# A change to a kernel

A Trainium2 kernel in raw Bass. Each change is traced through the code before it is run; then its result is given, and at the end why.

## The inputs

From the reference program:

~~~python
kernel_name = 'mk_prb_d4_jaxref_r8_6595e9'
~~~

The reference program's inputs, by name, type and shape:

~~~text
L0_attn_z: float32 [8, 256, 128]
L0_attn_wq: float32 [128, 64]
L0_attn_wk: float32 [128, 64]
L0_attn_wv: float32 [128, 64]
L0_attn_fcq_w: float32 [64, 1024]
L0_attn_fcq_b: float32 [1024]
L0_attn_fck_w: float32 [64, 1024]
L0_attn_fck_b: float32 [1024]
L0_attn_fcv_w: float32 [64, 1024]
L0_attn_fcv_b: float32 [1024]
L0_attn_fco_w: float32 [1024, 128]
L0_attn_fco_b: float32 [128]
L0_ffn_ln_g: float32 [128]
L0_ffn_ln_b: float32 [128]
L0_ffn_w_qkv_l: float32 [128, 1536]
L0_ffn_w_out_l: float32 [512, 128]
L0_ffn_null_q: float32 [128]
L0_ffn_rt_q: float32 [1, 128]
L0_ffn_rt_kv: float32 [1, 128]
L0_ffn_rms_g: float32 [128]
L0_ffn_w_q_h: float32 [128, 512]
L0_ffn_w_kv_h: float32 [128, 8, 128]
L0_ffn_null_kv: float32 [2, 8, 64]
L0_ffn_w_out_h: float32 [512, 128]
L1_attn_Wq: float32 [256, 128]
L1_attn_Wk: float32 [256, 128]
L1_attn_Wv: float32 [1024, 128]
L1_attn_Wk_enc: float32 [256, 128]
L1_attn_Wv_enc: float32 [1024, 128]
L1_attn_Wout: float32 [128, 1024]
L1_ffn_w_router: float32 [8, 128]
L1_ffn_w1: float32 [8, 128, 176]
L1_ffn_w2: float32 [8, 176, 128]
L1_ffn_w3: float32 [8, 128, 176]
L2_attn_w_qkv: float32 [384, 128]
L2_attn_w_proj: float32 [128, 128]
L2_attn_b_proj: float32 [128]
L2_ffn_Wr: float32 [128, 8]
L2_ffn_W1: float32 [8, 128, 512]
L2_ffn_W2: float32 [8, 512, 128]
L3_attn_W_in: float32 [512, 128]
L3_attn_conv_w: float32 [256, 1, 4]
L3_attn_conv_b: float32 [256]
L3_attn_W_x: float32 [33, 256]
L3_attn_A_log: float32 [256, 16]
L3_attn_D_param: float32 [256]
L3_attn_W_dt: float32 [256, 1]
L3_attn_b_dt: float32 [256]
L3_attn_W_out: float32 [128, 256]
L3_ffn_qweights: int32 [6, 128, 128]
L3_ffn_scales: float32 [6, 128, 8]
L3_ffn_biases: float32 [6, 128]
L3_ffn_lora_a: float32 [6, 32, 128]
L3_ffn_lora_b: float32 [6, 128, 32]
L3_ffn_ln_gamma: float32 [3, 128]
L3_ffn_ln_beta: float32 [3, 128]
~~~

## The kernel

This version passes the check below. Parts that the changes do not touch are left out, as marked.

~~~python
from contextlib import ExitStack, contextmanager
import numpy as np
import concourse.bass as bass
from concourse import mybir
F32 = mybir.dt.float32
I32 = mybir.dt.int32
BF16 = mybir.dt.bfloat16
ALU = mybir.AluOpType
ACT = mybir.ActivationFunctionType
AXX = mybir.AxisListType.X
BATCH, SEQ, DIM = 8, 256, 128
P = 128
TOKENS = BATCH * SEQ
TILES = TOKENS // P
SUB = SEQ // P
CHUNK = 512
CHUNKS = TOKENS // CHUNK
# ... lines 18 to 36 left out
L3_IN, L3_N, L3_CONV = 256, 16, 4
L3_DC = L3_IN // P
L3_R, L3_GROUP, L3_LIN = 32, 16, 6
PARTS, PART_ROWS = 3, 32
SPREAD_K = PARTS * PART_ROWS
# ... lines 42 to 45 left out
def signals(nc, *names):
    with ExitStack() as held:
        sems = {n: held.enter_context(nc.semaphore(n)) for n in names}
        yield Names(**sems)
        for s in sems.values():
            nc.sync.sem_clear(s)
        nc.all_engine_barrier()
# ... lines 53 to 63 left out
def layer_norm_stage(nc, k, loads=(), first=None):
    with signals(nc, "x_loaded", "weights_loaded", "dve_step", "moments_ready", "rstd_ready", "tile_normed", "group_turned", "group_saved") as s:
        with nc.Block() as block:
            @block.sync
            def _(sp):
                if first is not None:
                    sp.dma_start(k.x[:, :, :], first).then_inc(s.x_loaded, 16)
                    sp.dma_start(k.ident[:, :], k.dram["ident"]).then_inc(s.x_loaded, 16)
                for dst, src in loads:
                    sp.dma_start(dst, src).then_inc(s.weights_loaded, 16)
                if loads:
                    sp.wait_ge(s.weights_loaded, 16 * len(loads))
            @block.vector
            def _(dve):
                step = Steps(dve, s.dve_step)
                if first is not None:
                    dve.wait_ge(s.x_loaded, 32)
                for t in range(TILES):
                    step.add(nc.vector.bn_stats(k.stats[:, t, :], k.x[:, t, :]))
                step.wait()
                for t in range(TILES):
                    step.add(nc.vector.bn_aggr(k.moments[:, t, :], k.stats[:, t, :]))
                step.wait()
                step.add(nc.vector.tensor_scalar(k.rstd[:, :], k.moments[:, :, 1], LN_EPS, None, ALU.add))
                step.wait()
                nc.vector.reciprocal(k.rstd[:, :], k.rstd[:, :]).then_inc(s.moments_ready, 1)
                dve.wait_ge(s.rstd_ready, 1)
                for t in range(TILES):
                    nc.vector.tensor_scalar(k.xn[:, t, :], k.x[:, t, :], k.moments[:, t, 0:1], k.rstd[:, t:t + 1],
                                            ALU.subtract, ALU.mult).then_inc(s.tile_normed, 1)
            @block.tensor
            def _(pe):
                if first is not None:
                    pe.wait_ge(s.x_loaded, 32)
                for g in range(CHUNKS):
                    pe.wait_ge(s.tile_normed, CT * (g + 1))
                    if g >= 2:
                        pe.wait_ge(s.group_saved, g - 1)
                    for j in range(CT):
                        last = nc.tensor.transpose(bank(k, g % 2)[:, P * j:P * (j + 1)], k.xn[:, CT * g + j, :], k.ident[:, :])
                    last.then_inc(s.group_turned, 1)
            @block.scalar
            def _(act):
                act.wait_ge(s.moments_ready, 1)
                nc.scalar.activation(k.rstd[:, :], k.rstd[:, :], ACT.Sqrt).then_inc(s.rstd_ready, 1)
                for g in range(CHUNKS):
                    act.wait_ge(s.group_turned, g + 1)
                    nc.scalar.activation(k.xnT[:, CHUNK * g:CHUNK * (g + 1)], bank(k, g % 2)[:, :], ACT.Copy).then_inc(s.group_saved, 1)
def layer0_prepare_stage(nc, k, w):
    with signals(nc, "dve_step", "moments_ready", "factors_ready", "light_normed", "rms_normed", "turned", "saved", "logits_made", "logits_saved", "route_dve", "route_act",
                 "fused_made", "fused_saved", "nullw_made", "act_step", "pool_step", "scaled", "values_turned", "values_saved",
                 "folded", "folded_saved", "bias_made", "bias_summed", "bias_added", "mask_cast", "null_weighted") as s:
        with nc.Block() as block:
# ... lines 117 to 172 left out
            def _(act):
# ... lines 174 to 191 left out
                nc.scalar.activation(w.null_out[0:8, :], bank(k, 4)[0:8, 0:P], ACT.Copy).then_inc(s.act_step, 1)
                nc.scalar.activation(w.qkbias[:, 0, :], w.qkbias[:, 0, :], ACT.Copy, scale=HD ** -0.5).then_inc(s.act_step, 1)
                nc.scalar.preload_act_table_set("natural_log_exp_and_others")
                for i in range(1, DESCENTS - BATCH * DESCENTS_PER_SEQ):
# ... lines 196 to 200 left out
            def _(pool):
                nc.gpsimd.memset(w.null_out[:, :], 0.0).then_inc(s.pool_step, 1)
                nc.gpsimd.memset(k.null_probsT[:, :], 0.0).then_inc(s.pool_step, 1)
                for weights in (w.qkv_l, w.qkv_h):
                    nc.gpsimd.tensor_scalar(weights[:, 0, :], weights[:, 0, :], HD ** -0.5, None, ALU.mult).then_inc(s.scaled, 1)
                nc.gpsimd.tensor_copy(k.window_rows[:, :], k.window_f32[:, 0:P]).then_inc(s.mask_cast, 1)
                nc.gpsimd.tensor_copy(k.window_cols[:, :], k.window_f32[:, P:P + 2 * SEQ]).then_inc(s.mask_cast, 1)
                pool.wait_ge(s.bias_summed, 1)
                nc.gpsimd.tensor_tensor(k.x[:, :, :], k.x[:, :, :], w.obias[:, :].unsqueeze(1).to_broadcast([P, TILES, P]), ALU.add)\
                    .then_inc(s.bias_added, 1)
            @block.tensor
            def _(pe):
# ... lines 213 to 223 left out
                for b in range(BATCH):
                    last = nc.tensor.matmul(bank(k, 7)[0:16, 0:SEQ], w.route_tokens[:, b, :], k.xnT[:, SEQ * b:SEQ * (b + 1)],
                                            start=(b == 0), stop=(b == BATCH - 1))
# ... lines 227 to 230 left out
                for o in range(PAIRS):
                    last = nc.tensor.matmul(bank(k, 6)[:, 0:P], w.vbias[:, o:o + 1].to_broadcast([P, P]), w.wo[:, o, :],
# ... lines 233 to 260 left out
SEQS = BATCH
def pair_jobs(ffn):
    before, early, late = [], [[] for _ in range(SEQS * PAIRS + 4)], [[] for _ in range(SEQS * PAIRS + 4)]
# ... lines 264 to 273 left out
def pair_attention_stage(nc, k, b, c):
    ffn = c.kind == "l0ffn"
# ... lines 276 to 278 left out
    before, early, late = pair_jobs(ffn)
# ... lines 280 to 285 left out
        what, _, i = job
# ... lines 287 to 301 left out
    with signals(nc, "x_copied", "job_made", "act_saved_job", "dve_saved_job", "scores_ready", "negmax_ready", "key_max_ready", "probs_ready", "null_args",
# ... lines 303 to 308 left out
        with nc.Block() as block:
            @block.gpsimd
            def _(pool):
                def copy_inputs(q):
                    if q >= 2:
                        wait_made(pool, last_input_job(q - 2))
                    cols = slice(q * SEQ, (q + 1) * SEQ)
                    for i, src in enumerate((c.w.xlT, c.w.xrT) if ffn else (k.xnT,)):
                        nc.gpsimd.tensor_copy(k.xb[:, q % 2, i, :], src[:, cols]).then_inc(s.x_copied, 1)
                copy_inputs(0)
                copy_inputs(1)
                for q in range(SEQS):
                    if q + 2 < SEQS:
                        copy_inputs(q + 2)
# ... lines 323 to 421 left out
            def _(act):
                def do(job):
# ... lines 424 to 427 left out
                    if what == "values":
                        n = SUB * q + i // 2
                        ins = nc.scalar.activation(k.values[:, q % 2, i // 2, CHUNK:2 * CHUNK], jb[:, :], ACT.Copy, scale=k.route_w[:, 2, n:n + 1])
                    else:
                        ins = nc.scalar.activation(k.null_probsT[0:8, :], jb[0:8, 0:SEQ], ACT.Copy)
# ... lines 433 to 445 left out
                def save_turned(u):
                    if u >= PAIR_TBUF:
                        act.wait_ge(s.values_weighed, u - PAIR_TBUF + 1)
                    for j in range(2):
                        act.wait_ge(s.turned, 2 * u + j + 1)
                        nc.scalar.activation(k.probsT[:, 2 * (u % PAIR_TBUF) + j, :, :].rearrange("p a n -> p (a n)"), k.psum[TA + j][:, :], ACT.Copy)\
                            .then_inc(s.turned_saved, 1)
                def save_out(u):
                    act.wait_ge(s.values_weighed, u + 1)
                    nc.scalar.activation(k.outT[:, u // PAIRS % 2, u % PAIRS, :], k.psum[OB][:, 0:SEQ], ACT.Copy).then_inc(s.out_saved, 1)
# ... lines 456 to 580 left out
def route_stage(nc, k, w):
    with signals(nc, "dve_step", "scored", "exped", "weighted", "sent", "spread", "turned", "cols_saved") as s:
        with nc.Block() as block:
            @block.vector
            def _(dve):
# ... lines 586 to 598 left out
                for b in range(BATCH):
# ... lines 600 to 617 left out
                step.add(nc.vector.tensor_tensor(selected.rearrange("p (b t) -> p b t", t=SUB), selected.rearrange("p (b t) -> p b t", t=SUB),
                                                 by_token[:, 0:BATCH, :], ALU.mult))
                step.add(nc.vector.tensor_copy(k.route_w[:, 2, :].rearrange("p (b t) -> p b t", t=SUB), by_token[:, BATCH:2 * BATCH, :]))
            @block.scalar
            def _(act):
                act.wait_ge(s.scored, 1)
                nc.scalar.activation(k.route_exp[:, :], k.logits[:, :], ACT.Exp).then_inc(s.exped, 1)
            @block.sync
            def _(sp):
                sp.wait_ge(s.scored, 1)
                sp.dma_start(k.scratch, k.logits[0:BATCH, :]).then_inc(s.sent, 16)
                sp.wait_ge(s.sent, 16)
                sp.dma_start(w.scores_all[:, :, :].rearrange("p b n -> p (b n)"),
                             k.scratch.rearrange("b n -> (b n)").partition_broadcast(P)).then_inc(s.spread, 16)
            @block.tensor
            def _(pe):
                pe.wait_ge(s.scored, 1)
                for t in range(SUB):
                    nc.tensor.transpose(k.psum[0][:, 16 * t:16 * (t + 1)], k.logits[:, P * t:P * (t + 1)], k.ident[0:16, 0:16])
                pe.wait_ge(s.weighted, 1)
                for t in range(SUB):
                    last = nc.tensor.transpose(k.psum[0][:, 16 * (SUB + t):16 * (SUB + t + 1)], k.route_arg[:, P * t:P * (t + 1)],
                                               k.ident[0:16, 0:16])
                last.then_inc(s.turned, 1)
def narrow_jobs():
    pre, early, late = [[[] for _ in range(QUADS * BATCH + 9)] for _ in range(3)]
    before = [("straight", 0, 0), ("swapped", 0, 0), ("straight", 0, 1), ("swapped", 0, 1)]
    for q in range(BATCH):
# ... lines 646 to 653 left out
    for q in range(1, BATCH + 3):
        early[QUADS * q].append(("values_output", q, 0))
    return before, pre, early, late
def narrow_attention_stage(nc, k, w):
    N = QUADS * BATCH
# ... lines 659 to 661 left out
    before, pre, early, late = narrow_jobs()
    order = before + [job for g in steps for job in pre[g] + early[g] + late[g]]
    number = {job: i for i, job in enumerate(order)}
    uses = [(kind, g - after) for g in steps for kind, after in (("scores", 0), ("turned", T_AFTER)) if 0 <= g - after < N]
# ... lines 666 to 679 left out
    with signals(nc, "job_made", "job_saved", "query_ready", "sum_ready", "keys_ready", "scores_ready", "max_taken",
# ... lines 681 to 685 left out
        with nc.Block() as block:
            @block.gpsimd
            def _(pool):
                nc.gpsimd.memset(k.row_max[:, :, :, :, :], 0.0).then_inc(s.ones_set, 1)
                nc.gpsimd.memset(w.padded_values[:, :, :, :, L2_D:L2_D + 1], 1.0).then_inc(s.ones_set, 1)
                for m in range(2 * BATCH):
                    q, i = m // 2, m % 2
                    if m == 2:
                        nc.gpsimd.tensor_tensor(k.x[:, :, :], k.x[:, :, :], w.obias[:, :].unsqueeze(1).to_broadcast([P, TILES, P]), ALU.add)\
                            .then_inc(s.bias_added, 1)
                    wait_saved(pool, ("swapped", q, i))
                    if q >= 2:
                        pool.wait_ge(s.scores_ready, QUADS * (q - 1))
                        wait_saved(pool, ("max_turn", q - 2, 0))
                    nc.gpsimd.tensor_tensor(k.query[:, q % 2, i, :], k.rot_a[:, m % 2, 0, :], k.rot_b[:, m % 2, 0, :], ALU.add).then_inc(s.query_ready, 1)
                    nc.gpsimd.tensor_tensor(k.key_sum[:, m % 2, :], k.rot_a[:, m % 2, 1, :], k.rot_b[:, m % 2, 1, :], ALU.add).then_inc(s.sum_ready, 1)
                    if q >= 3:
                        pool.wait_ge(s.turned_ready, QUADS * (q - 2))
                    pool.wait_ge(s.sum_ready, m + 1)
                    for one in range(2):
                        nc.gpsimd.tensor_scalar(k.masked_keys[:, q % 3, 2 * i + one, :], k.key_sum[:, m % 2, :], w.head_rows[:, one:one + 1],
                                                w.head_rows[:, 2 + one:3 + one], ALU.mult, ALU.add).then_inc(s.keys_ready, 1)
            @block.tensor
            def _(pe):
                def do(job):
# ... lines 711 to 733 left out
                    else:
                        if q <= BATCH:
# ... lines 736 to 743 left out
                def wait_banks(use):
                    n = use_of[use]
                    for back, half in ((1, 0), (2, 1)):
                        if n >= back:
                            kind, g = uses[n - back]
                            pe.wait_ge(s.max_taken if kind == "scores" else s.probs_ready, 2 * g + half + 1)
# ... lines 750 to 800 left out
            def _(act):
# ... lines 802 to 808 left out
                def save_out(g):
# ... lines 810 to 813 left out
                    nc.scalar.activation(k.outT[:, q % 2, n, :], k.psum[OB][:, 0:SEQ], ACT.Copy).then_inc(s.out_saved, 1)
# ... lines 815 to 822 left out
            def _(dve):
                def do(job):
# ... lines 825 to 839 left out
                    elif what == "out_turn":
# ... lines 841 to 846 left out
                        ins = nc.vector.tensor_tensor(k.mix[:, i, :].rearrange("p (g j d) -> p g j d", g=QUADS, d=L2_D), turned[:, :, :, 0:L2_D],
                                                      k.quad_recip[:, i, :, :].unsqueeze(3).to_broadcast([P, QUADS, 4, L2_D]), ALU.mult)
                    elif what == "y_turn":
                        ins = nc.vector.tensor_copy(k.yT[:, 0, :], jb[:, 0:SEQ])
                    else:
                        if q <= BATCH:
# ... lines 853 to 883 left out
def taylor_jobs():
    N = QUADS * BATCH
    slots = [[[] for _ in range(N + 4)] for _ in range(3)]
    first = [("query_keys", 0, 0), ("enc_keys", 0, 0), ("query_keys", 0, 1)]
    for q in range(BATCH):
# ... lines 889 to 900 left out
def taylor_attention_stage(nc, k, w):
    N = QUADS * BATCH
# ... lines 903 to 907 left out
    before, slots = taylor_jobs()
# ... lines 909 to 921 left out
    with signals(nc, "job_made", "act_saved_job", "dve_saved_job", "scores_ready", "squared", "kernel_ready", "weighed", "product_saved", "norm_ready", "recip_ready",
# ... lines 923 to 927 left out
        with nc.Block() as block:
            @block.gpsimd
            def _(pool):
                low, high = slice(0, L1_ENC), slice(L1_ENC, P)
                nc.gpsimd.memset(w.values1[:, :, :, :, HD:V1], 1.0).then_inc(s.background, 1)
                for n, (rows, cols, value) in enumerate(((low, slice(HD, V1), 1.0), (high, slice(V1 + HD, 2 * V1), 1.0), (low, slice(V1, 2 * V1), 0.0),
                                                         (high, slice(0, V1), 0.0))):
                    pool.wait_ge(s.background, n + 1)
                    nc.gpsimd.memset(w.v_enc[rows, :, :, cols], value).then_inc(s.background, 1)
# ... lines 937 to 1027 left out
            def _(act):
                def do(job):
# ... lines 1030 to 1034 left out
                    if what == "values":
# ... lines 1036 to 1038 left out
                        ins = nc.scalar.activation(w.values1[:, q % 2, t, PAIRS * half:PAIRS * (half + 1), 0:HD], jb[:, :].rearrange("p (h d) -> p h d", d=HD),
                                                   ACT.Copy)
                    elif what == "enc_values":
                        nc.scalar.activation(w.v_enc[0:L1_ENC, q % 2, :, 0:HD], jb[0:L1_ENC, :].rearrange("p (o d) -> p o d", d=HD), ACT.Copy)
                        ins = nc.scalar.activation(w.v_enc[L1_ENC:P, q % 2, :, V1:V1 + HD], jb[L1_ENC:P, :].rearrange("p (o d) -> p o d", d=HD), ACT.Copy)
                    else:
                        if q >= 2 and i == 0:
                            wait_made(act, ("output", q - 2, 0))
                        ins = nc.scalar.activation(k.outT[:, q % 2, 2 * i:2 * i + 2, :].rearrange("p o n -> p (o n)"), jb[:, :], ACT.Copy)
# ... lines 1048 to 1056 left out
                def save_product(g, c):
# ... lines 1058 to 1061 left out
                    nc.scalar.activation(w.product[:, c, :], ob[:, 0:4 * V1], ACT.Copy).then_inc(s.product_saved, 1)
# ... lines 1063 to 1073 left out
            def _(dve):
# ... lines 1075 to 1094 left out
                def finish_kernel(g):
                    for c in range(2):
                        dve.wait_ge(s.squared, 3 * g + c + 1)
                        A = w.kernel[:, g % 2, 2 * c:2 * c + 2, :]
                        nc.vector.scalar_tensor_tensor(A, A, 1.0, w.causal[:, :].unsqueeze(1).to_broadcast([P, 2, WIDE]), ALU.add, ALU.mult)\
# ... lines 1100 to 1103 left out
                def normalise(g, c):
# ... lines 1105 to 1113 left out
                    nc.vector.tensor_tensor(w.y[:, g % 2, c, :, :].rearrange("p t (j d) -> p t j d", j=2), parts[:, :, :, 0:HD],
                                            w.recip[:, n % 2, :, :].unsqueeze(3).to_broadcast([P, SUB, 2, HD]), ALU.mult).then_inc(s.normed, 1)
# ... lines 1116 to 1130 left out
def gate_stage(nc, k, w_router, renormalise, zeros=(), picks=None):
    E = 8
    with signals(nc, "logits_made", "centred", "exped", "dve_step", "gated", "turned", "saved", "picks_made", "pool_step") as s:
        with nc.Block() as block:
            @block.gpsimd
            def _(pool):
                nc.gpsimd.memset(k.gate_split[:, :, :, :], 0.0).then_inc(s.pool_step, 1)
                for z in zeros:
                    nc.gpsimd.memset(z, 0.0)
                if picks is not None:
                    nc.gpsimd.tensor_copy(picks[0], picks[1])
            @block.tensor
            def _(pe):
                for t in range(TILES):
                    last = nc.tensor.matmul(k.psum[0][:, E * t:E * (t + 1)], k.xnT[:, P * t:P * (t + 1)], w_router, start=True, stop=True)
                last.then_inc(s.logits_made, 1)
                pe.wait_ge(s.gated, 1)
                for g in range(CHUNKS):
                    for j in range(CT):
                        last = nc.tensor.transpose(k.psum[1 + g][0:SPREAD_K, P * j:P * (j + 1)],
                                                   k.gate_split[:, CT * g + j, :, :].rearrange("p a e -> p (a e)"), k.ident[:, :])
                    last.then_inc(s.turned, 1)
            @block.scalar
            def _(act):
                act.wait_ge(s.centred, 1)
                nc.scalar.activation(k.gate[:, :, :], k.gate[:, :, :], ACT.Exp).then_inc(s.exped, 1)
                for g in range(CHUNKS):
                    act.wait_ge(s.turned, g + 1)
                    nc.scalar.activation(k.row_parts[:, CHUNK * g:CHUNK * (g + 1)], k.psum[1 + g][0:SPREAD_K, :], ACT.Copy).then_inc(s.saved, 1)
            @block.vector
            def _(dve):
                step = Steps(dve, s.dve_step)
                logits = k.psum[0][:, 0:E * TILES].rearrange("p (t e) -> p t e", e=E)
                per_tile = k.gate_sum[:, :].unsqueeze(2).to_broadcast([P, TILES, E])
# ... lines 1165 to 1176 left out
                for j in range(E):
                    rival = k.gate[:, :, j:j + 1]
                    if j > 0:
                        step.add(nc.vector.tensor_tensor(k.gate_cmp[:, j, :, 0:j], rival.to_broadcast([P, TILES, j]), k.gate[:, :, 0:j], ALU.is_gt))
                    if j < E - 1:
                        step.add(nc.vector.tensor_tensor(k.gate_cmp[:, j, :, j + 1:E], rival.to_broadcast([P, TILES, E - 1 - j]),
# ... lines 1183 to 1217 left out
def swiglu_experts_stage(nc, k, c, w):
    HB = 3
    with signals(nc, "up_ready", "silu_ready", "product_ready", "hidden_ready", "down_done", "y_made", "y_saved", "y_turned", "x_added") as s:
        with nc.Block() as block:
            @block.tensor
            def _(pe):
                xs, gs = k.xnT[:, bass.ds(c * CHUNK, CHUNK)], k.row_parts[:, bass.ds(c * CHUNK, CHUNK)]
                for i in range(L1_HC + 1):
                    if i < L1_HC:
                        if i >= 2:
                            pe.wait_ge(s.hidden_ready, i - 1)
                        cols = slice(P * i, P * (i + 1))
                        nc.tensor.matmul(k.psum[i % 2][:, :], w.w1[:, cols], xs, start=True, stop=True)
                        nc.tensor.matmul(k.psum[2 + i % 2][:, :], w.w3[:, cols], xs, start=True, stop=True)
                        nc.tensor.matmul(k.psum[4 + i % 2][:, :], w.expert_of[:, cols], gs, start=True, stop=True).then_inc(s.up_ready, 1)
                    if i >= 1:
                        pe.wait_ge(s.hidden_ready, i)
                        last = nc.tensor.matmul(k.psum[6][:, :], w.w2[:, i - 1, :], w.hidden[:, (i - 1) % HB, :], start=(i == 1),
                                                stop=(i == L1_HC))
                        last.then_inc(s.down_done, 1)
                finish_chunk_pe(nc, k, pe, s)
            @block.scalar
            def _(act):
                for i in range(L1_HC):
                    act.wait_ge(s.up_ready, i + 1)
                    if i >= 2:
                        act.wait_ge(s.product_ready, i - 1)
                    nc.scalar.activation(w.silu[:, i % 2, :], k.psum[i % 2][:, :], ACT.Silu).then_inc(s.silu_ready, 1)
                act.wait_ge(s.down_done, L1_HC)
                nc.scalar.activation(k.y_chunk[:, :], k.psum[6][:, :], ACT.Copy).then_inc(s.y_saved, 1)
            @block.vector
            def _(dve):
                for i in range(L1_HC):
                    dve.wait_ge(s.silu_ready, i + 1)
                    if i >= HB:
                        dve.wait_ge(s.down_done, i - HB + 1)
                    hid = w.hidden[:, i % HB, :]
                    nc.vector.tensor_tensor(hid, w.silu[:, i % 2, :], k.psum[2 + i % 2][:, :], ALU.mult).then_inc(s.product_ready, 1)
                    dve.wait_ge(s.product_ready, i + 1)
                    nc.vector.tensor_tensor(hid, hid, k.psum[4 + i % 2][:, :], ALU.mult).then_inc(s.hidden_ready, 1)
                finish_chunk_dve(nc, k, dve, s, c)
def relu_experts_stage(nc, k, c, w):
    HB, UB, STEPS = 3, 4, L2_E * L2_FC
    with signals(nc, "gate_made", "gate_saved", "up_ready", "hidden_ready", "down_done", "y_saved", "y_turned", "x_added") as s:
        with nc.Block() as block:
            @block.tensor
            def _(pe):
                xs, gs = k.xnT[:, bass.ds(c * CHUNK, CHUNK)], k.row_parts[:, bass.ds(c * CHUNK, CHUNK)]
                def spread(e):
                    if e >= 2:
                        pe.wait_ge(s.gate_saved, e - 1)
                    nc.tensor.matmul(k.psum[4 + e % 2][:, :], k.pick_row[0:SPREAD_K, e:e + 1].to_broadcast([SPREAD_K, P]), gs, start=True, stop=True)\
                        .then_inc(s.gate_made, 1)
                spread(0)
                for i in range(STEPS + 2):
                    if i < STEPS:
# ... lines 1274 to 1278 left out
                    if i >= 2:
                        j = i - 2
                        pe.wait_ge(s.hidden_ready, j + 1)
                        nc.tensor.matmul(k.psum[6][:, :], w.w2[:, j, :], w.hidden[:, j % HB, :], start=(j == 0), stop=(j == STEPS - 1))\
# ... lines 1283 to 1285 left out
            def _(act):
                for e in range(L2_E):
                    act.wait_ge(s.gate_made, e + 1)
                    if e >= 2:
                        act.wait_ge(s.hidden_ready, L2_FC * (e - 1))
                    nc.scalar.activation(w.gate_all[:, e % 2, :], k.psum[4 + e % 2][:, :], ACT.Copy).then_inc(s.gate_saved, 1)
                act.wait_ge(s.down_done, STEPS)
                nc.scalar.activation(k.y_chunk[:, :], k.psum[6][:, :], ACT.Copy).then_inc(s.y_saved, 1)
            @block.vector
            def _(dve):
                for i in range(STEPS):
                    dve.wait_ge(s.up_ready, i + 1)
                    dve.wait_ge(s.gate_saved, i // L2_FC + 1)
                    if i >= HB:
                        dve.wait_ge(s.down_done, i - HB + 1)
                    nc.vector.scalar_tensor_tensor(w.hidden[:, i % HB, :], k.psum[i % UB][:, :], 0.0, w.gate_all[:, i // L2_FC % 2, :],
                                                   ALU.max, ALU.mult).then_inc(s.hidden_ready, 1)
                finish_chunk_dve(nc, k, dve, s, c)
L3_RING = 4
# ... lines 1305 to 1314 stand in the diff
                nc.gpsimd.memset(w.projT[:, :], 0.0).then_inc(s.cleared, 1)
                nc.gpsimd.memset(w.decay[:, :, :, 0:1], 0.0).then_inc(s.cleared, 1)
            @block.tensor
            def _(pe):
                n = 0
                for m in range(2 * L3_DC):
                    for g in range(CHUNKS):
# ... lines 1322 to 1335 left out
                pe.wait_ge(s.linear_saved, 2)
                for g in range(CHUNKS):
                    for m in range(L3_DC):
                        last = nc.tensor.matmul(k.psum[g][0:SPREAD_K + 1, :], w.w_x[:, m, :], w.xs[:, m, CHUNK * g:CHUNK * (g + 1)],
                                                start=(m == 0), stop=(m == L3_DC - 1))
                    last.then_inc(s.proj_made, 1)
                for t in range(TILES):
                    for m in range(L3_DC):
                        last = nc.tensor.matmul(k.psum[7][:, L3_N * t:L3_N * (t + 1)], w.xs[:, m, P * t:P * (t + 1)], w.w_x[:, m, 0:L3_N],
                                                start=(m == 0), stop=(m == L3_DC - 1))
                last.then_inc(s.b_made, 1)
                pe.wait_ge(s.proj_saved, CHUNKS)
                for m in range(L3_DC):
                    if m == 1:
                        pe.wait_ge(s.parts_cut, CHUNKS)
                    for g in range(CHUNKS):
                        if m == 0 and g == CHUNKS - 1:
                            pe.wait_ge(s.b_saved, 1)
                        last = nc.tensor.matmul(k.psum[4 * (1 - m) + g][:, :], w.w_dt[:, m, :], w.projT[:, CHUNK * g:CHUNK * (g + 1)], start=True, stop=True)
                    last.then_inc(s.dt_made, 1)
            @block.scalar
            def _(act):
                n = 0
                for m in range(2 * L3_DC):
                    for g in range(CHUNKS):
                        act.wait_ge(s.in_made, n + 1)
                        seqs = slice(2 * g, 2 * g + 2)
                        if m < L3_DC:
                            last = nc.scalar.activation(w.padded[:, m, seqs, L3_CONV - 1:], k.psum[n % 4][:, :].rearrange("p (b n) -> p b n", b=2), ACT.Copy)
# ... lines 1365 to 1372 left out
                for i in range(2):
                    width = (4, 2)[i]
                    nc.scalar.activation(w.linearT[:, 4 * i:4 * i + width, :].rearrange("p l n -> p (l n)"), k.psum[6 + i][:, 0:P * width], ACT.Copy)\
                        .then_inc(s.linear_saved, 1)
                act.wait_ge(s.cleared, 2)
                for g in range(CHUNKS):
                    act.wait_ge(s.proj_made, g + 1)
                    nc.scalar.activation(w.projT[0:SPREAD_K + 1, CHUNK * g:CHUNK * (g + 1)], k.psum[g][0:SPREAD_K + 1, :], ACT.Copy)\
                        .then_inc(s.proj_saved, 1)
                    nc.scalar.activation(k.row_parts[:, CHUNK * g:CHUNK * (g + 1)], k.psum[g][0:SPREAD_K, :], ACT.Copy).then_inc(s.parts_cut, 1)
                act.wait_ge(s.rest_left, 1)
                for part in (second, third):
                    nc.scalar.activation(k.row_parts[part, :], rest[part, :], ACT.Copy).then_inc(s.parts_cut, 1)
# ... lines 1386 to 1394 left out
            def _(dve):
# ... lines 1396 to 1399 left out
                step.add(nc.vector.tensor_tensor(grouped, grouped, w.scales[:, :].unsqueeze(2).to_broadcast([P, L3_LIN * P // L3_GROUP, L3_GROUP]),
# ... lines 1401 to 1408 left out
                for m in range(L3_DC):
                    dve.wait_ge(s.in_saved, CHUNKS * (m + 1))
                    out = w.xs[:, m, :].rearrange("p (b n) -> p b n", b=BATCH)
# ... lines 1412 to 1419 left out
                dve.wait_ge(s.b_made, 1)
                nc.vector.tensor_copy(w.b_cols[:, :, :].rearrange("p t n -> p (t n)"), k.psum[7][:, 0:L3_N * TILES]).then_inc(s.b_saved, 1)
                dve.wait_ge(s.parts_cut, CHUNKS)
                nc.vector.tensor_tensor(rest, w.projT[0:SPREAD_K, :], k.row_parts[:, :], ALU.subtract).then_inc(s.rest_left, 1)
# ... lines 1424 to 1430 left out
                nc.vector.tensor_tensor(k.row_parts[third, :], rest[third, :], k.row_parts[third, :], ALU.subtract)
# ... lines 1432 to 1440 left out
def dve_units(u):
    return sum(turns_weighted_by_dve(i) for i in range(u))
def pool_units(u):
    return u - dve_units(u)
def ssm_scan_stage(nc, k, w):
    STEPS = CHUNKS * L3_N
    UNITS = STEPS * L3_DC
# ... lines 1448 to 1458 stand in the diff
                    if q == 0:
                        pass
                    elif q >= 2:
                        pe.wait_ge(s.x_added, q - 1)
                    for j in range(CT):
                        for m in range(L3_DC):
                            at = L3_DC * j + m
                            last = nc.tensor.transpose(k.psum[acc(q, at // 4)][:, P * (at % 4):P * (at % 4 + 1)],
                                                       w.xdt[:, m, CHUNK * q + P * j:CHUNK * q + P * (j + 1)], k.ident[:, :])
                    last.then_inc(s.inputs_turned, 1)
                def turn_parts(r):
                    pe.wait_ge(s.parts_scaled, CT * (r + 1))
                    for m in range(L3_DC):
                        u = L3_DC * r + m
                        if u >= PARTS_RING:
                            pe.wait_ge(s.scanned, u - PARTS_RING + 1)
# ... lines 1475 to 1486 stand in the diff
                        pe.wait_ge(s.inputs_saved, q + 1)
                    for m in range(L3_DC):
                        u = L3_DC * r + m
                        if turns_weighted_by_dve(u):
                            pe.wait_ge(s.dve_weighted, dve_units(u + 1))
                        else:
                            pe.wait_ge(s.pool_weighted, pool_units(u + 1))
                        nc.tensor.matmul(k.psum[acc(q, m)][:, :], k.ident[:, :], w.weighted[:, u % RING, :],
                                         start=(n == 0), stop=(n == L3_N - 1)).then_inc(s.summed, 1)
                def project(q):
                    pe.wait_ge(s.y_ready, L3_DC * (q + 1))
                    for j in range(CT):
                        for m in range(L3_DC):
                            last = nc.tensor.matmul(k.psum[acc(q, 0)][:, P * j:P * (j + 1)], w.gated[:, m, P * j:P * (j + 1)], w.w_out[:, m, :],
                                                    start=(m == 0), stop=(m == L3_DC - 1))
                    last.then_inc(s.out_made, 1)
                turn_inputs(0)
# ... lines 1504 to 1510 stand in the diff
                        project(q - 1)
                    if n == TURN_AT and q + 1 < CHUNKS:
                        turn_inputs(q + 1)
                for r in range(STEPS - LATE, STEPS):
                    accumulate(r)
                project(CHUNKS - 1)
            @block.scalar
            def _(act):
                def save_inputs(q):
                    act.wait_ge(s.inputs_turned, q + 1)
                    if q >= 2:
                        act.wait_ge(s.parts_scaled, CT * L3_N * (q - 1))
                    nc.scalar.activation(w.xdtT[:, q % 2, :, :].rearrange("p j d -> p (j d)"), k.psum_all[:, CHUNK * acc(q, 0):CHUNK * (acc(q, 1) + 1)],
                                         ACT.Copy).then_inc(s.inputs_saved, 1)
                save_inputs(0)
                for r in range(STEPS):
                    q, n = r // L3_N, r % L3_N
                    if r >= 2:
                        act.wait_ge(s.parts_turned, L3_DC * (r - 1))
                    if n == 0:
                        act.wait_ge(s.inputs_saved, q + 1)
                    for j in range(CT):
                        nc.scalar.activation(w.parts[:, r % 2, j, :], w.xdtT[:, q % 2, j, :], ACT.Copy, scale=w.b_cols[:, CT * q + j, n:n + 1])\
                            .then_inc(s.parts_scaled, 1)
                    for m in range(L3_DC):
                        u = L3_DC * r + m
                        if u >= L3_RING:
                            act.wait_ge(s.scanned, u - L3_RING + 1)
# ... lines 1539 to 1551 stand in the diff
            def _(pool):
                for u in range(UNITS):
# ... lines 1554 to 1560 stand in the diff
                        .then_inc(s.pool_weighted, 1)
            @block.vector
            def _(dve):
                def scan(u):
                    dve.wait_ge(s.parts_turned, u + 1)
                    dve.wait_ge(s.decay_ready, u + 1)
                    if u >= RING:
                        if turns_weighted_by_dve(u - RING):
                            dve.wait_ge(s.dve_weighted, dve_units(u - RING + 1))
                        else:
                            dve.wait_ge(s.pool_weighted, pool_units(u - RING + 1))
                    nc.vector.tensor_tensor_scan(w.state[:, u % RING, :], w.decay[:, u % L3_RING, :, :].rearrange("p b n -> p (b n)"),
# ... lines 1573 to 1579 stand in the diff
                        .then_inc(s.dve_weighted, 1)
                def gate(q):
                    dve.wait_ge(s.summed, PER_Q * (q + 1))
                    if q >= 1:
                        dve.wait_ge(s.out_made, q)
                    for m in range(L3_DC):
                        cols = slice(CHUNK * q, CHUNK * (q + 1))
# ... lines 1587 to 1608 left out
def quantised_ffn_stage(nc, k, w):
    BLOCKS = L3_LIN // 2
    with signals(nc, "first_made", "first_biased", "dve_step", "moments_ready", "rstd_ready", "normed", "turned", "gelu_ready", "second_made",
                 "h_ready", "h_turned", "x_added") as s:
        with nc.Block() as block:
# ... lines 1614 to 1646 left out
            def _(act):
                n = 0
                for blk in range(BLOCKS):
                    act.wait_ge(s.moments_ready, blk + 1)
                    nc.scalar.activation(k.rstd[:, :], k.rstd[:, :], ACT.Sqrt).then_inc(s.rstd_ready, 1)
                    for g in range(CHUNKS):
                        act.wait_ge(s.turned, n + 1)
                        if n >= 2:
                            act.wait_ge(s.second_made, n - 1)
                        nc.scalar.activation(w.gelu[:, n % 2, :], k.psum[4 + n % 2][:, :], ACT.Gelu, scale=w.gamma[:, blk:blk + 1],
                                             bias=w.beta[:, blk:blk + 1]).then_inc(s.gelu_ready, 1)
                        n += 1
            @block.vector
            def _(dve):
                step = Steps(dve, s.dve_step)
                for blk in range(BLOCKS):
                    for g in range(CHUNKS):
# ... lines 1664 to 1666 left out
                        bias = w.bias_rows[:, blk, :].unsqueeze(1).to_broadcast([P, CT, P])
# ... lines 1668 to 1695 left out
def layer3(nc, k, d):
    with ExitStack() as held:
        def sb(name, shape, dt=F32):
            return held.enter_context(nc.sbuf_tensor(name, shape, dt))
        w = Names(
            w_in=sb("w_in", [P, 4 * P]), conv_w=sb("conv_w", [P, L3_DC, L3_CONV]), conv_b=sb("conv_b", [P, L3_DC]),
            w_x=sb("w_x", [P, L3_DC, SPREAD_K + 1]), a_neg=sb("a_neg", [P, L3_DC, L3_N]), d_skip=sb("d_skip", [P, L3_DC]),
# ... lines 1703 to 1706 left out
            xs=sb("xs", [P, L3_DC, TOKENS]), z=sb("z", [P, L3_DC, TOKENS]), dt=sb("dt", [P, L3_DC, TOKENS]), xdt=sb("xdt", [P, L3_DC, TOKENS]),
            projT=sb("projT", [P, TOKENS]), decay=sb("decay", [P, L3_RING, CHUNK // SEQ, SEQ]), b_cols=sb("b_cols", [P, TILES, L3_N]))
        loads = [(w.w_in[:, :], d["w_in3"]), (w.conv_w[:, :, :], d["conv_w"]), (w.conv_b[:, :], d["conv_b"]), (w.w_x[:, :, :], d["w_x"]),
# ... lines 1710 to 1712 left out
                 (w.bias_rows[:, :, :].rearrange("p l n -> p (l n)"), d["bias_rows"].partition_broadcast(P)), (w.bias_cols[:, :], d["bias_cols"])]
        layer_norm_stage(nc, k, loads)
        with nc.sbuf_tensor("padded", [P, L3_DC, BATCH, L3_CONV - 1 + SEQ], F32) as padded:
            w.padded = padded
            ssm_prepare_stage(nc, k, w)
        with ExitStack() as scan:
            def sc(name, shape):
                return scan.enter_context(nc.sbuf_tensor(name, shape, F32))
            w.c_all, w.weighted, w.state = sc("c_all", [P, 3, CHUNK]), sc("weighted", [P, 6, CHUNK]), sc("state", [P, 6, CHUNK])
            w.parts, w.xdtT, w.gated = sc("parts", [P, 2, CT, L3_IN]), sc("xdtT", [P, 2, CT, L3_IN]), sc("gated", [P, L3_DC, CHUNK])
            ssm_scan_stage(nc, k, w)
        with ExitStack() as ffn:
            w.y = k.xn
            w.hT = ffn.enter_context(nc.sbuf_tensor("hT", [P, TOKENS], F32))
            w.gelu = ffn.enter_context(nc.sbuf_tensor("gelu", [P, 2, CHUNK], F32))
            quantised_ffn_stage(nc, k, w)
def layer0(nc, k, d):
    with ExitStack() as held:
        def sb(name, shape):
            return held.enter_context(nc.sbuf_tensor(name, shape, F32))
        w = Names(
# ... lines 1734 to 1738 left out
            route_tokens=sb("route_tokens", [P, BATCH, 16]), xlT=sb("xlT", [P, TOKENS]), xrT=sb("xrT", [P, TOKENS]),
            null_out=sb("null_out", [P, P]), earlier=k.gate_cmp[:, 0:4, :, :].rearrange("p j t e -> p (j t e)").rearrange("p (t n) -> p t n", t=SUB), compare=k.masked_scores[:, :, :, :].rearrange("p i t n -> p (i t) n"),
            scores_all=k.probs[:, 0:4, :, :].rearrange("p i t n -> p (i t) n"))
        loads = [(w.cols[:, :], d["cols"]), (w.inT[:, :, :], d["inT"]), (w.fc[:, :, :], d["fc"]), (w.qkbias[:, :, :], d["qkbias"]),
                 (w.vbias[:, :], d["vbias"]), (w.obias[:, :], d["obias0"].partition_broadcast(P)), (w.wv[:, :], d["wv0"]),
                 (w.wo[:, :, :], d["wo0"]), (w.qkv_l[:, :, :], d["qkv_l"]), (w.qkv_h[:, :, :], d["qkv_h"]), (w.wo_l[:, :, :], d["wo_l"]),
                 (w.wo_h[:, :, :], d["wo_h"]), (w.null_row, d["null_k"].partition_broadcast(P)), (w.null_v[:, :, :], d["null_v"]),
                 (w.null_q[:, :], d["null_q"].partition_broadcast(P)), (w.route_tokens[:, :, :], d["route_tokens"]), (k.logk[:, :], d["logk"]),
# ... lines 1747 to 1750 left out
        main = Names(
            kind="l0", w=w, wq=lambda p: w.fused[:, 0, P * p:P * (p + 1)], wk=lambda p: w.fused[:, 1, P * p:P * (p + 1)],
# ... lines 1753 to 1757 left out
        routed = Names(
            kind="l0ffn", w=w, wq=lambda p: of(p, 0), wk=lambda p: of(p, 1), wv=lambda half: (w.qkv_h if half else w.qkv_l)[:, 2, :],
            value=lambda q, h, kt: k.values[:, q % 2, kt, HD * h:HD * (h + 1)], wo=lambda o: (w.wo_l if o < 4 else w.wo_h)[:, o % 4, :])
        pair_attention_stage(nc, k, 0, routed)
def layer1(nc, k, d):
    with ExitStack() as held:
        def sb(name, shape):
            return held.enter_context(nc.sbuf_tensor(name, shape, F32))
        w = Names(
# ... lines 1767 to 1769 left out
            expert_of=held.enter_context(nc.sbuf_tensor("expert_of", [SPREAD_K, L1_E * L1_H], BF16)), causal=sb("causal", [P, SEQ + P]),
# ... lines 1771 to 1778 left out
        expert_of = k.probs[:, :, :, :].rearrange("p i t n -> p (i t n)")[0:SPREAD_K, 0:L1_E * L1_H]
# ... lines 1780 to 1788 left out
def layer2(nc, k, d):
    with ExitStack() as held:
# ... lines 1791 to 1796 left out
        pick_row = k.probs[:, 0, 0, 0:PART_ROWS]
        loads = [(pick_row, d["pick_row"]), (w.w_rot[:, :, :], d["w_rot"]), (w.w_v[:, :], d["w_v2"]), (w.wo[:, :], d["wo2"]), (w.obias[:, :], d["obias2"].partition_broadcast(P)), (w.head_rows[:, :], d["head_rows"]),
                 (w.router[:, :], d["router2"]), (w.w1[:, :], d["w1_2"]), (w.w2[:, :, :], d["w2_2"])]
        layer_norm_stage(nc, k, loads)
        gate_stage(nc, k, w.router[:, :], True, zeros=(w.padded_values[:, :, :, :, :],), picks=(k.pick_row[:, :], pick_row))
# ... lines 1802 to 1804 left out
def store_stage(nc, k, out):
    with signals(nc, "stored") as s:
        with nc.Block() as block:
            @block.sync
            def _(sp):
                sp.dma_start(out, k.x[:, :, :]).then_inc(s.stored, 16)
                sp.wait_ge(s.stored, 16)
def build(nc, d, out, layers=4):
    with ExitStack() as held:
# ... lines 1814 to 1820 stand in the diff
            logits=sb("logits", [16, SEQ]), logit_max=sb("logit_max", [16, 1]), neg_a=sb("neg_a", [16, 1]), floor_m=sb("floor_m", [16, 1]),
            logk=sb("logk", [16, 1]), route_arg=sb("route_arg", [16, SEQ]), route_exp=sb("route_exp", [16, SEQ]),
            route_sum=sb("route_sum", [16, 1]), route_log=sb("route_log", [16, 1]), route_cols=sb("route_cols", [P, 2, SUB, 16]),
            rank=sb("rank", [P, 2, TILES]), route_w=sb("route_w", [P, 3, TILES]), route_b=sb("route_b", [P, 3, SEQS * SUB]),
            window_rows=sb("window_rows", [P, P], BF16), window_cols=sb("window_cols", [P, SUB * SEQ], BF16), head16=sb("head16", [P, 2]),
            rot_cos=sb("rot_cos", [P, 2, SEQ]), rot_sin=sb("rot_sin", [P, 2, SEQ]),
            row_parts=sb("row_parts", [SPREAD_K, TOKENS], BF16), pick_row=sb("pick_row", [P, PART_ROWS], BF16),
            gate_rounded=sb("gate_rounded", [P, TILES, 8], BF16), gate=sb("gate", [P, TILES, 8]), gate_sum=sb("gate_sum", [P, TILES]),
            gate_rank=sb("gate_rank", [P, TILES, 8]), gate_cmp=sb("gate_cmp", [P, 8, TILES, 8]), y_chunk=sb("y_chunk", [P, CHUNK]))
        k.psum = [k.psum_all[:, CHUNK * i:CHUNK * (i + 1)] for i in range(8)]
        k.banks = k.psum_all[:, :].rearrange("p (b n) -> p b n", n=CHUNK)
        with ExitStack() as attn:
# ... lines 1833 to 1836 left out
            k.gate_split = k.keys[:, 0:TILES * SPREAD_K // SEQ, :].rearrange("p h n -> p (h n)")\
# ... lines 1838 to 1877 left out
def lay_out(i):
# ... lines 1879 to 1903 left out
    rt = z((P, BATCH, 16), f)
    for b in range(BATCH):
        rt[:, b, b] = i["L0_ffn_rt_q"][0]
        rt[:, b, BATCH + b] = i["L0_ffn_rt_kv"][0]
    a["route_tokens"] = rt
    a["logk"] = np.log(np.array([[KQ]] * BATCH + [[KKV]] * BATCH, f))
# ... lines 1910 to 1936 left out
    a["expert_of"] = (np.arange(L1_E * L1_H)[None, :] // L1_H == r[:SPREAD_K, None] % PART_ROWS).astype(f)
    a["pick_row"] = (np.arange(PART_ROWS)[None, :] == r[:, None] % PART_ROWS).astype(f)
# ... lines 1939 to 1959 left out
    a["w_x"] = np.concatenate([w_x[:, :, :2 * L3_N]] * PARTS + [w_x[:, :, 2 * L3_N:]], 2)
    a["a_log"] = rows_first(i["L3_attn_A_log"], L3_DC)
    w_dt = z((P, L3_DC, P), f)
    w_dt[SPREAD_K] = i["L3_attn_W_dt"].reshape(L3_DC, P)
# ... lines 1964 to 1975 left out
def kernel(**inputs):
# ... lines 1977 to 1980 left out
    d = {n: nc.dram_tensor(n + "_dram", v.shape, mybir.dt.from_np(v.dtype), kind="ExternalInput").ap() for n, v in arrays.items()}
    d["x"] = d["x"].rearrange("b (s p) n -> p (b s) n", p=P)
    out = nc.dram_tensor("out_dram", (BATCH, SEQ, DIM), F32, kind="ExternalOutput").ap()
# ... lines 1984 to 1986 left out
~~~

## The check

Each version is built for the chip and then run in the instruction-level simulator with its race detector on. The run must end, and the outputs must be finite and agree with the reference within bounds. A version can fail by a data race, a semaphore race, a deadlock, NaN or inf, wrong values, a read of memory that it has not written, or a refusal by the build. The simulator fills memory that was never written with NaN and refuses most reads of bytes that still belong to an earlier tile. The race detector takes semaphore waits and drains, with what follows from them, as order. Queue order serves between TensorE's matmuls and transposes, except in the row-tile case below; on another engine it does not order a compute instruction's write after an earlier compute instruction's read, whatever the distance. It also counts as data races, when nothing orders them, two engines on one PSUM bank and 32-partition quadrant, reads included; two matmuls from different row tiles of one tiling mode into one bank and quadrant; and two Pool instructions in which different Q7 cores both read or both write the same 16 partitions, the cores being counted from each operand's start partition. A wait on an engine's compute instruction covers its earlier compute instructions. Most reads of SBUF or PSUM bytes last written under another tensor's name are refused, padding included.

## Change 1, to the kernel above

~~~diff
--- before.py
+++ after.py
@@ -1305,10 +1305,15 @@
 def ssm_prepare_stage(nc, k, w):
     with signals(nc, "cleared", "in_made", "in_saved", "x_saved", "conv_made", "ssm_ready", "proj_made", "proj_saved", "dt_made", "dt_biased",
                  "dt_folded", "dt_exped", "dt_logged", "decay_exped", "dve_step", "parts_cut", "rest_left", "conv_step", "lora_made", "linear_made", "linear_turned",
-                 "linear_saved", "b_made", "b_saved") as s:
+                 "linear_saved", "b_made", "b_saved", "c_stored") as s:
         rest = w.padded[:, :, :, :].rearrange("p m b n -> p (m b n)")[0:SPREAD_K, 0:TOKENS]
         second, third = slice(PART_ROWS, 2 * PART_ROWS), slice(2 * PART_ROWS, SPREAD_K)
         with nc.Block() as block:
+            @block.sync
+            def _(sp):
+                sp.wait_ge(s.proj_saved, CHUNKS)
+                sp.dma_start(k.c_rows, w.projT[L3_N:2 * L3_N, :]).then_inc(s.c_stored, 16)
+                sp.wait_ge(s.c_stored, 16)
             @block.gpsimd
             def _(pool):
                 nc.gpsimd.memset(w.padded[:, :, :, 0:L3_CONV - 1], 0.0).then_inc(s.cleared, 1)
@@ -1448,11 +1453,21 @@
     RING, PARTS_RING, C_RING, LATE = 6, 3, 3, 2
     PER_Q = L3_N * L3_DC
     TURN_AT, GATE_AT, OUT_AT, ADD_AT = 10, 6, 5, 18
-    with signals(nc, "inputs_turned", "inputs_saved", "parts_scaled", "parts_turned", "c_spread", "c_saved", "decay_ready", "scanned", "pool_weighted",
+    with signals(nc, "inputs_turned", "inputs_saved", "parts_scaled", "parts_turned", "c_loaded", "decay_ready", "scanned", "pool_weighted",
                  "dve_weighted", "summed", "skipped", "y_ready", "out_made", "x_added") as s:
         def acc(q, m):
             return 4 + 2 * (q % 2) + m
         with nc.Block() as block:
+            @block.sync
+            def _(sp):
+                for r in range(STEPS):
+                    q, n = r // L3_N, r % L3_N
+                    if r >= C_RING:
+                        done = L3_DC * (r - C_RING + 1)
+                        sp.wait_ge(s.pool_weighted, pool_units(done))
+                        if dve_units(done):
+                            sp.wait_ge(s.dve_weighted, dve_units(done))
+                    sp.dma_start(w.c_all[:, r % C_RING, :], k.c_rows[n, CHUNK * q:CHUNK * (q + 1)].partition_broadcast(P)).then_inc(s.c_loaded, 16)
             @block.tensor
             def _(pe):
                 def turn_inputs(q):
@@ -1475,12 +1490,6 @@
                         for j in range(CT):
                             last = nc.tensor.transpose(k.psum[u % PARTS_RING][:, P * j:P * (j + 1)], w.parts[:, r % 2, j, P * m:P * (m + 1)], k.ident[:, :])
                         last.then_inc(s.parts_turned, 1)
-                def spread_c(r):
-                    q, n = r // L3_N, r % L3_N
-                    if r >= 1:
-                        pe.wait_ge(s.c_saved, r)
-                    nc.tensor.matmul(k.psum[3][:, :], k.pick_row[0:SPREAD_K, L3_N + n:L3_N + n + 1].to_broadcast([SPREAD_K, P]),
-                                     k.row_parts[:, CHUNK * q:CHUNK * (q + 1)], start=True, stop=True).then_inc(s.c_spread, 1)
                 def accumulate(r):
                     q, n = r // L3_N, r % L3_N
                     if n == 0:
@@ -1504,7 +1513,6 @@
                 for r in range(STEPS):
                     q, n = r // L3_N, r % L3_N
                     turn_parts(r)
-                    spread_c(r)
                     if r >= LATE:
                         accumulate(r - LATE)
                     if n == OUT_AT and q >= 1:
@@ -1539,13 +1547,6 @@
                         nc.scalar.activation(w.decay[:, u % L3_RING, :, 1:],
                                              w.dt[:, m, CHUNK * q:CHUNK * (q + 1)].rearrange("p (b n) -> p b n", n=SEQ)[:, :, 1:],
                                              ACT.Exp, scale=w.a_neg[:, m, n:n + 1]).then_inc(s.decay_ready, 1)
-                    act.wait_ge(s.c_spread, r + 1)
-                    if r >= C_RING:
-                        done = L3_DC * (r - C_RING + 1)
-                        act.wait_ge(s.pool_weighted, pool_units(done))
-                        if dve_units(done):
-                            act.wait_ge(s.dve_weighted, dve_units(done))
-                    nc.scalar.activation(w.c_all[:, r % C_RING, :], k.psum[3][:, :], ACT.Copy).then_inc(s.c_saved, 1)
                     if n == TURN_AT and q + 1 < CHUNKS:
                         save_inputs(q + 1)
             @block.gpsimd
@@ -1554,7 +1555,7 @@
                     if turns_weighted_by_dve(u):
                         continue
                     pool.wait_ge(s.scanned, u + 1)
-                    pool.wait_ge(s.c_saved, u // L3_DC + 1)
+                    pool.wait_ge(s.c_loaded, 16 * (u // L3_DC + 1))
                     if u >= RING:
                         pool.wait_ge(s.summed, u - RING + 1)
                     nc.gpsimd.tensor_tensor(w.weighted[:, u % RING, :], w.state[:, u % RING, :], w.c_all[:, u // L3_DC % C_RING, :], ALU.mult)\
@@ -1573,7 +1574,7 @@
                                                  k.psum[u % PARTS_RING][:, :], 0.0, ALU.mult, ALU.add).then_inc(s.scanned, 1)
                 def weigh(u):
                     dve.wait_ge(s.scanned, u + 1)
-                    dve.wait_ge(s.c_saved, u // L3_DC + 1)
+                    dve.wait_ge(s.c_loaded, 16 * (u // L3_DC + 1))
                     if u >= RING:
                         dve.wait_ge(s.summed, u - RING + 1)
                     nc.vector.tensor_tensor(w.weighted[:, u % RING, :], w.state[:, u % RING, :], w.c_all[:, u // L3_DC % C_RING, :], ALU.mult)\
@@ -1814,7 +1815,7 @@
         def sb(name, shape, dt=F32):
             return held.enter_context(nc.sbuf_tensor(name, shape, dt))
         k = Names(
-            dram=d, scratch=nc.dram_tensor("scratch", (BATCH, SEQ), F32, kind="Internal").ap(),
+            dram=d, c_rows=nc.dram_tensor("c_rows", (L3_N, TOKENS), F32, kind="Internal").ap(), scratch=nc.dram_tensor("scratch", (BATCH, SEQ), F32, kind="Internal").ap(),
             psum_all=held.enter_context(nc.psum_tensor("psum_all", [P, 8 * CHUNK], F32)),
             x=sb("x", [P, TILES, P]), xn=sb("xn", [P, TILES, P]), xnT=sb("xnT", [P, TOKENS]), ident=sb("ident", [P, P]),
             stats=sb("stats", [P, TILES, 6]), moments=sb("moments", [P, TILES, 2]), rstd=sb("rstd", [P, TILES]), rms=sb("rms", [P, TILES]),
~~~

### Trace

1. The diff, hunk by hunk.
 - `ssm_prepare_stage`: adds semaphore `c_stored` and an SP block that stores `w.projT[16:32, :]` to DRAM `k.c_rows` after `proj_saved` >= 4.
 - `ssm_scan_stage` signals: `c_spread` and `c_saved` go, `c_loaded` comes. A new SP loop of 64 DMAs fills `w.c_all[:, r % 3, :]`.
 - Tensor block: `spread_c` (PSUM bank 3, `k.pick_row`, `k.row_parts`) and its call are removed.
 - Scalar block: the copy from bank 3 to `c_all` goes, with its waits on `c_spread`, `pool_weighted` and `dve_weighted`.
 - Pool and Vector: `c_saved >= r + 1` becomes `c_loaded >= 16 * (r + 1)`, with r = u // 2.
 - `build`: adds `c_rows`, an Internal DRAM tensor of (16, 2048) F32.

2. Does the store carry the right rows? `a["w_x"]` is three copies of the first `2 * L3_N` = 32 columns, followed by the dt column. So `projT` rows 0:16 hold B and rows 16:32 hold C. The removed matmul picked column `L3_N + n` of `pick_row`, which is ones on rows 16+n, 48+n and 80+n, and so summed the three BF16 parts of that C row. `c_rows[n]` now holds the F32 row itself, at least as exact. Shapes are [16, 2048] on both sides. Values agree.

3. Is `projT` complete when SP reads it? ACT writes `w.projT[0:SPREAD_K + 1, CHUNK * g:...]` and increments `proj_saved` once for each g in 0..3. `sp.wait_ge(s.proj_saved, CHUNKS)` needs all four. The earlier zeroing memset is ordered through `act.wait_ge(s.cleared, 2)`. The printed later users, the PE matmul and the Vector subtract into `rest`, only read `projT`. Some lines of that stage are left out, so a later writer there cannot be examined.

4. Is the DRAM tensor written before its first read? All 16 x 2048 elements are stored, SP waits `c_stored >= 16` inside the block, and the same SP issues the later loads. The Trainium skill's DMA page says that the full completion count means that the data has landed, so the read after write through DRAM is ordered.

5. Operand legality of the loads. The source `k.c_rows[n, 512*q : 512*(q+1)].partition_broadcast(P)` is a row of 512 repeated over 128 partitions; the destination is [128, 512] F32, contiguous inside each partition. There is no cast, and the queue is SP. `route_stage` already uses the same broadcast form from DRAM `scratch`. A broadcast source may repeat. `c_all` stays [P, 3, CHUNK], so SBUF does not grow.

6. Is a `c_all` slot overwritten while being read? Trip r = 3 writes slot 0, last used for r = 0 (u = 0, 1). There `done` = 2, and SP waits `pool_weighted >= pool_units(2)` and, where nonzero, `dve_weighted >= dve_units(2)`. Trip r = 63 uses `done` = 122, covering u up to 121, which is r = 60 in slot 0. Each weighted increment sits on the multiply that reads `c_all`. The write after read is covered by those two waits.

7. Removed waits. ACT loses the throttle on the weighted semaphores and on `c_spread`. Its remaining writes keep guards: `parts` by `parts_turned >= 2*(r-1)`, `decay` by `scanned >= u - 3`, and `xdtT` by `inputs_turned` plus `parts_scaled`. PE loses only `c_saved`, which protected bank 3, no longer used by the printed scan lines. Banks 0..2 are still guarded by `scanned >= u - 2`.

8. Can it deadlock? SP at r = 3 needs r = 0 weighed, which needs `c_loaded >= 16` and `scanned >= 2`; neither needs DMA 3. At r = 63 it needs r = 60 weighed, which needs 976 = 16*61, available from DMAs 0..60. In every case the dependency goes to an earlier r, so no cycle closes through SP.

9. Does `c_loaded >= 16 * (r + 1)` identify DMA r? First trips: SP issues r = 0, 1 and 2 with no wait between them, because the only guard is `if r >= C_RING`. All three carry `.then_inc(s.c_loaded, 16)` on the same semaphore. The consumer of u = 0 waits for 16. That count can come from DMA 0's sixteen engine increments, from DMA 1's, or from a mixture, for example 9 of DMA 0, 5 of DMA 1 and 2 of DMA 2.

10. Does one SP queue close that? The DMA page denies it: completion is not FIFO per issuing engine, and it describes two DMAs in flight sharing a semaphore, where the wait for 16*(k+1) passes before DMA k has landed. It asks for one semaphore per in-flight slot. Here three slots share one.

11. Is it only a start-up effect? Middle trip: SP at r = 20 has proof that r = 17 was weighed, hence that `c_loaded` once reached 16*18 = 288. DMAs 18 and 19 may still be in flight when DMA 20 starts. The consumer of r = 18 waits for 304, which increments of 19 or 20 can supply. Last trips: r = 61, 62 and 63 may overlap; only the wait for 1024 = 16*64 is unambiguous, being the total. The ambiguity lasts through the whole loop.

12. How do the older waits differ? `layer_norm_stage` shares `weights_loaded` over many DMAs but waits for `16 * len(loads)`, the total, and `x_loaded` is waited at 32 with two DMAs. Those waits admit one set of increments. `c_loaded` is the printed case that waits for a partial count with several transfers open.

13. Weighing. The storing, addressing, ring reuse and removed guards hold. The fault is the shared `c_loaded`: the wait for 16 on u = 0 can be met by increments of DMA 0, 1 or 2. The same gap leaves the multiply's read of `c_all` slot 0 unordered with DMA 0's write, so a data race is the second reading. Values in a simulated order might well be right. The ambiguous wait is present on the first scan trip, so the forecast is a semaphore race; the residual doubt is whether the detector treats one queue's DMAs as ordered.

Verdict before the run: it fails with a semaphore race (chance of passing: 17 in 100).

### Result

The version failed with a semaphore race.

~~~text
SemaphoreRace: Pool (I-18051) waits for semaphore $143 c_loaded >= 16, which can be met by SP (I-16244) (incremented it to 16) and also by SP (I-16246) (incremented it to 48): on hardware the wait may pass after either.
~~~

## Trying a fix

Step 9 found it: Pool's wait for `c_loaded` >= 16 belongs to r = 0, I-16244 is DMA 0, and I-16246, reaching 48, is DMA 2. Each ring slot needs its own semaphore, waited by both Pool and Vector at 16 * (r // 3 + 1).

~~~diff
--- before.py
+++ after.py
@@ -1454,6 +1454,7 @@
     PER_Q = L3_N * L3_DC
     TURN_AT, GATE_AT, OUT_AT, ADD_AT = 10, 6, 5, 18
-    with signals(nc, "inputs_turned", "inputs_saved", "parts_scaled", "parts_turned", "c_loaded", "decay_ready", "scanned", "pool_weighted",
+    with signals(nc, "inputs_turned", "inputs_saved", "parts_scaled", "parts_turned", "c_loaded0", "c_loaded1", "c_loaded2", "decay_ready", "scanned", "pool_weighted",
                  "dve_weighted", "summed", "skipped", "y_ready", "out_made", "x_added") as s:
+        c_loaded = (s.c_loaded0, s.c_loaded1, s.c_loaded2)
         def acc(q, m):
             return 4 + 2 * (q % 2) + m
@@ -1468,5 +1469,5 @@
                         if dve_units(done):
                             sp.wait_ge(s.dve_weighted, dve_units(done))
-                    sp.dma_start(w.c_all[:, r % C_RING, :], k.c_rows[n, CHUNK * q:CHUNK * (q + 1)].partition_broadcast(P)).then_inc(s.c_loaded, 16)
+                    sp.dma_start(w.c_all[:, r % C_RING, :], k.c_rows[n, CHUNK * q:CHUNK * (q + 1)].partition_broadcast(P)).then_inc(c_loaded[r % C_RING], 16)
             @block.tensor
             def _(pe):
@@ -1556,5 +1557,5 @@
                         continue
                     pool.wait_ge(s.scanned, u + 1)
-                    pool.wait_ge(s.c_loaded, 16 * (u // L3_DC + 1))
+                    pool.wait_ge(c_loaded[u // L3_DC % C_RING], 16 * (u // L3_DC // C_RING + 1))
                     if u >= RING:
                         pool.wait_ge(s.summed, u - RING + 1)
@@ -1575,5 +1576,5 @@
                 def weigh(u):
                     dve.wait_ge(s.scanned, u + 1)
-                    dve.wait_ge(s.c_loaded, 16 * (u // L3_DC + 1))
+                    dve.wait_ge(c_loaded[u // L3_DC % C_RING], 16 * (u // L3_DC // C_RING + 1))
                     if u >= RING:
                         dve.wait_ge(s.summed, u - RING + 1)
~~~

DMA r + 3 is issued only after both units of r are weighed, and each weighing follows its wait, so a slot's semaphore has one transfer open. Slot 0 ends at 16 * 22 = 352, slots 1 and 2 at 336. The net cost is two semaphores. The doubt left is a hidden fault in the left-out lines, perhaps an order that ACT's removed waits supplied; the printed guards suggest none. Chance of passing: 88 in 100.

The patched version passed the check.

The pass confirms that one semaphore per `c_all` slot removes the reported race, and no data race or wrong value shows behind it; the patched version was not run on a chip. The patch cures the fault: the loads, the DRAM row store and three loads in flight all remain, at the price of two more semaphores. The Pool and Vector waits were patched together, so neither is proven alone.

## Why change 1 failed

Among loads that each add 16 to one semaphore, an increment that a wait does not count is safe only if ordered after that wait or after the counted increments; the second and third loads are ordered after neither. Before the change, ACT filled the ring and `c_saved` counted one engine's copies in order. A chip could be harmed as well: the Trainium skill's DMA page reports stale partitions on trn2 in one test program with this pattern.

The trace in hindsight. The forecast was right, and step 10, which holds, decided it, together with the mixed count of step 9. The result settles the doubt in step 13 on whether the detector treats loads from one queue as ordered: it does not order their completion increments. The data race named there as the second reading was not reported; in the patched version the per-slot wait orders the landed load before the multiply. Step 3 could not examine left-out lines for later writers of `projT`; the pass of the patched version shows no fault there in the simulator.

To carry over. When an engine-made ring buffer becomes a DMA-filled one, check whether several loads can be in flight on one semaphore while a consumer waits for less than their total. If so, give each in-flight slot its own semaphore, or order each later load after that wait or after the increments that it counts.
